# Reordered start-up loads, weight preparation folded into the first squeeze tile of each half, and output stores cut into four and paced

A Trainium2 kernel in raw Bass, reviewed for correctness before it was run.

## The reference

~~~python
import numpy as np
import jax
import jax.numpy as jnp
def _softmax(x, axis=-1):
    return jax.nn.softmax(x, axis=axis)
def _gelu(x):
    return jax.nn.gelu(x, approximate=True)
def _silu(x):
    return jax.nn.silu(x)
def _sigmoid(x):
    return jax.nn.sigmoid(x)
def _layernorm(x, axis=-1, eps=1e-05):
    m = jnp.mean(x, axis=axis, keepdims=True)
    v = jnp.var(x, axis=axis, keepdims=True)
    return (x - m) / jnp.sqrt(v + eps)
def _scatter_add(tgt, idx, src, axis=0):
    return tgt.at[idx].add(src)
def _segment_sum(src, seg, n):
    return jax.ops.segment_sum(src, seg, n)
kernel_name = 'mk_rec_standalone_d1_rec_r8_756f7b'
def setup_inputs(seed: int=0):
    np.random.seed(seed)
    _w = jnp.asarray
    def _rec_inputs():
        import jax
        import jax.numpy as jnp
        _rk = jax.random.key(seed)
        r_x = -7.10856e-05 + 0.999911 * jax.random.normal(jax.random.fold_in(_rk, 1), (512, 512, 64), jnp.float32)
        return r_x
    r_x = _rec_inputs()
    def _L0_rec_setup():
        import jax, jax.numpy as jnp
        import numpy as np
        B, DIM, C = (256, 512, 64)
        INTER = DIM // 4
        EPS = 1e-05
        key = jax.random.key(seed)
        ks = jax.random.split(key, 14)
        def n(k, shape, scale=0.05):
            return jax.random.normal(k, shape, dtype=jnp.float32) * scale
        return {'x': jax.random.normal(ks[0], (B, DIM, C), dtype=jnp.float32), 'W1': n(ks[1], (C, INTER, DIM)), 'b1': n(ks[2], (C, INTER)), 'g1': 1.0 + n(ks[3], (C, INTER)), 'be1': n(ks[4], (C, INTER)), 'm1': n(ks[5], (C, INTER)), 'v1': jax.random.uniform(ks[6], (C, INTER), dtype=jnp.float32, minval=0.5, maxval=1.5), 'W2': n(ks[7], (C, DIM, INTER)), 'b2': n(ks[8], (C, DIM)), 'g2': 1.0 + n(ks[9], (C, DIM)), 'be2': n(ks[10], (C, DIM)), 'm2': n(ks[11], (C, DIM)), 'v2': jax.random.uniform(ks[12], (C, DIM), dtype=jnp.float32, minval=0.5, maxval=1.5)}
    _L0_rec_all = _L0_rec_setup()
    _L0_rec_in = {k: v for k, v in _L0_rec_all.items() if k in ('W1', 'b1', 'g1', 'be1', 'm1', 'v1', 'W2', 'b2', 'g2', 'be2', 'm2', 'v2')}
    del _L0_rec_all
    return {'r_x': r_x, 'L0_rec_W1': _L0_rec_in['W1'], 'L0_rec_b1': _L0_rec_in['b1'], 'L0_rec_g1': _L0_rec_in['g1'], 'L0_rec_be1': _L0_rec_in['be1'], 'L0_rec_m1': _L0_rec_in['m1'], 'L0_rec_v1': _L0_rec_in['v1'], 'L0_rec_W2': _L0_rec_in['W2'], 'L0_rec_b2': _L0_rec_in['b2'], 'L0_rec_g2': _L0_rec_in['g2'], 'L0_rec_be2': _L0_rec_in['be2'], 'L0_rec_m2': _L0_rec_in['m2'], 'L0_rec_v2': _L0_rec_in['v2']}
def reference(r_x, L0_rec_W1, L0_rec_b1, L0_rec_g1, L0_rec_be1, L0_rec_m1, L0_rec_v1, L0_rec_W2, L0_rec_b2, L0_rec_g2, L0_rec_be2, L0_rec_m2, L0_rec_v2):
    import jax
    import jax.numpy as jnp
    def _L0_rec_ref(x, W1, b1, g1, be1, m1, v1, W2, b2, g2, be2, m2, v2):
        import jax, jax.numpy as jnp
        import numpy as np
        B, DIM, C = (256, 512, 64)
        INTER = DIM // 4
        EPS = 1e-05
        h = jnp.einsum('bdc,cid->bci', x, W1) + b1[None]
        h = (h - m1[None]) * (g1[None] * jax.lax.rsqrt(v1 + EPS)[None]) + be1[None]
        h = jax.nn.relu(h)
        y = jnp.einsum('bci,cdi->bcd', h, W2) + b2[None]
        y = (y - m2[None]) * (g2[None] * jax.lax.rsqrt(v2 + EPS)[None]) + be2[None]
        w = jax.nn.sigmoid(jnp.transpose(y, (0, 2, 1)))
        return w
    y = _L0_rec_ref(r_x, L0_rec_W1, L0_rec_b1, L0_rec_g1, L0_rec_be1, L0_rec_m1, L0_rec_v1, L0_rec_W2, L0_rec_b2, L0_rec_g2, L0_rec_be2, L0_rec_m2, L0_rec_v2)
    return y
_drawn_inputs = setup_inputs
def setup_inputs(seed=0):
    import zlib
    import numpy as np
    out = dict(_drawn_inputs(seed))
    spreads = {}
    factors = {'L0_rec_b1': 5.659,
     'L0_rec_g1': 4.965,
     'L0_rec_be1': 5.899,
     'L0_rec_m1': 5.697,
     'L0_rec_g2': 200.0,
     'L0_rec_be2': 24.268,
     'L0_rec_v2': 21.836}
    for name, (base, spread) in spreads.items():
        noise = np.random.default_rng([zlib.crc32(name.encode()), seed]).standard_normal(out[name].shape)
        drawn = base * np.exp(spread * noise) if base else spread * noise
        out[name] = jnp.asarray(drawn.astype(out[name].dtype))
    for name, factor in factors.items():
        out[name] = (out[name] * factor).astype(out[name].dtype)
    return out
~~~

## The kernel before

This version passed the check below.

~~~python
import concourse.bass as bass
from concourse import mybir
from contextlib import ExitStack
def squeeze_expand_gate_kernel(nc, x, W1, b1, g1, be1, m1, v1, W2, b2, g2, be2, m2, v2, out):
    fp32, bf16 = mybir.dt.float32, mybir.dt.bfloat16
    ALU = mybir.AluOpType
    ACT = mybir.ActivationFunctionType
    P = nc.NUM_PARTITIONS
    EPS = 1e-5
    B, D, C = x.shape
    I = W1.shape[1]
    assert I == P and D % P == 0
    HALVES = 2
    TILES = B // (HALVES * P)
    CHUNKS = D // P
    BANK = 512
    GC = BANK // P
    GROUPS = C // GC
    LAST_T, LAST_J, LAST_G = TILES - 1, CHUNKS - 1, GROUPS - 1
    assert TILES == 2
    LOT = 2
    LOTS = GROUPS // LOT
    RAW = 4
    PIECES = 4
    STORES = 2
    PAIRS = C // 2
    PARTS = 3
    MM_BANKS = 4
    N_PHASE = CHUNKS * TILES * GROUPS
    N_ITEMS = CHUNKS * GROUPS
    with ExitStack() as ctx:
        def sb(name, shape, dt=fp32):
            return ctx.enter_context(nc.sbuf_tensor(name, shape, dt))
        def sem(name):
            return ctx.enter_context(nc.semaphore(name))
        h = sb("h", [P, C, TILES * P])
        wt = sb("wt", [P, C * P])
        wt_c = wt[:, :].rearrange("p (c n) -> p c n", c=C)
        spread = sb("spread", [P, C * P])
        shifts = spread[:, :].rearrange("p (g d c) -> p g d c", g=GROUPS, c=GC)
        slots = [sb(f"slot{t}", [P, P, C]) for t in range(TILES)]
        turned = [sb(f"turned{s}", [P, GC, P]) for s in range(2)]
        raw = [sb(f"raw{s}", [P, LOT * GC, P]) for s in range(RAW)]
        ident = sb("ident", [P, P])
        ones_at = sb("ones_at", [PARTS * PAIRS, PAIRS], bf16)
        s1t = sb("s1t", [P, C])
        t1t = sb("t1t", [P, C])
        s2t = sb("s2t", [P, CHUNKS, PAIRS, 2])
        t2p = sb("t2p", [PARTS * PAIRS, 2, D], bf16)
        R1, R2 = C, PARTS * PAIRS
        E2 = 2 * D
        tmp1 = h[:, C - 4:C, :].rearrange("p c b -> p (c b)")
        assert 7 * I <= 4 * TILES * P and 7 * E2 + E2 // 2 <= C * P
        prm1 = [tmp1[0:R1, k * I:(k + 1) * I] for k in range(7)]
        prm2 = [spread[0:R2, k * E2:(k + 1) * E2] for k in range(7)]
        part_bf = spread[0:R2, 7 * E2:7 * E2 + E2 // 2].bitcast(bf16)
        scale1, shift1, scale2 = prm1[1], prm1[0], prm2[1]
        psum = [ctx.enter_context(nc.psum_tensor(f"bank{k}", [P, BANK], fp32)) for k in range(8)]
        mm_bank = psum[0:MM_BANKS]
        turn_bank = psum[4:6]
        prep_bank1, spread_bank1 = [psum[6]], [psum[7]]
        prep_bank2, spread_bank2 = [psum[6], psum[4]], [psum[7], psum[5]]
        ident_made = sem("ident_made")
        params_loaded = [sem(f"params{k}_loaded") for k in (1, 2)]
        dve_step = sem("dve_step")
        root_asked = sem("root_asked")
        root_done = sem("root_done")
        bn1_worked = sem("bn1_worked")
        bn2_worked = sem("bn2_worked")
        bn_turned = sem("bn_turned")
        bn1_ready = sem("bn1_ready")
        bn2_ready = sem("bn2_ready")
        x_loaded = [sem(f"x_loaded{t}") for t in range(TILES)]
        raw_loaded = [sem(f"raw_loaded{s}") for s in range(RAW)]
        raw_scaled = sem("raw_scaled")
        turn_made = sem("turn_made")
        turn_copied = sem("turn_copied")
        prep_made = sem("prep_made")
        prep_copied = sem("prep_copied")
        spread_made = sem("spread_made")
        spread_copied = sem("spread_copied")
        group_made = sem("group_made")
        group_taken = sem("group_taken")
        relu_done = sem("relu_done")
        sigm_done = sem("sigm_done")
        stored = [sem(f"stored{t}") for t in range(TILES)]
        def products(half, phase, j, t, g):
            return (TILES * GROUPS) * j + (N_PHASE * (2 * half + phase) + t * GROUPS + g + 1)
        def turns(half, j, t, g):
            return (TILES * GROUPS) * j + (N_PHASE * half + t * GROUPS + g + 1)
        def items(half, phase, j, g):
            return GROUPS * j + (N_ITEMS * (2 * half + phase) + g + 1)
        def lots(half, phase, j, q):
            return LOTS * j + (N_ITEMS // LOT * (2 * half + phase) + q + 1)
        def spreads(half, j, g):
            return GROUPS * j + (N_ITEMS * half + g + 1)
        block = ctx.enter_context(nc.Block())
        @block.sync
        def _(sp):
            def load_x(half, j, t, p):
                n = P // PIECES
                row = (half * TILES + t) * P
                sp.dma_start(slots[t][:, p * n:(p + 1) * n, :],
                             x[row:row + P, bass.ds(j * P + p * n, n), :]).then_inc(x_loaded[t], 16)
            def load_lot(half, phase, j, q):
                if type(j) is int and lots(half, phase, j, q) > RAW or type(j) is not int:
                    sp.wait_ge(prep_made, items(half, phase, j, LOT * (q - RAW) + LOT - 1))
                c = slice(q * LOT * GC, (q + 1) * LOT * GC)
                src = (W1[c, :, bass.ts(j, P)].rearrange("c i d -> i c d") if phase == 0 else
                       W2[c, bass.ts(j, P), :].rearrange("c d i -> d c i"))
                sp.dma_start(raw[q % RAW][:, :, :], src).then_inc(raw_loaded[q % RAW], 16)
            for q in range(RAW):
                load_lot(0, 0, 0, q)
            for p in range(PIECES):
                load_x(0, 0, 0, p)
                load_lot(0, 0, 0, RAW + p)
            for p in range(PIECES):
                load_x(0, 0, LAST_T, p)
            for half in range(HALVES):
                with sp.Fori(0, LAST_J) as j:
                    for q in range(RAW):
                        load_lot(half, 0, j + 1, q)
                    sp.wait_ge(turn_made, turns(half, j, 0, LAST_G))
                    for p in range(PIECES):
                        load_x(half, j + 1, 0, p)
                        load_lot(half, 0, j + 1, RAW + p)
                    sp.wait_ge(turn_made, turns(half, j, LAST_T, LAST_G))
                    for p in range(PIECES):
                        load_x(half, j + 1, LAST_T, p)
                with sp.Fori(0, CHUNKS) as k:
                    for q in range(LOTS):
                        load_lot(half, 1, k, q)
                if half < HALVES - 1:
                    for q in range(LOTS):
                        load_lot(half + 1, 0, 0, q)
                    for t in range(TILES):
                        sp.wait_ge(stored[t], 16 * STORES * CHUNKS * (half + 1))
                        for p in range(PIECES):
                            load_x(half + 1, 0, t, p)
        @block.gpsimd
        def _(pool):
            nc.gpsimd.memset(ident[:, :], 0.0).then_inc(ident_made, 1)
            pool.wait_ge(ident_made, 1)
            nc.gpsimd.affine_select(out=ident[:, :], in_=ident[:, :], compare_op=ALU.not_equal, fill=1.0,
                                    base=0, pattern=[[-1, P]], channel_multiplier=1).then_inc(ident_made, 1)
            def scale_lot(half, phase, j, q, scales):
                use = (LOTS // RAW) * (CHUNKS * (2 * half + phase)) + q // RAW + 1
                pool.wait_ge(raw_loaded[q % RAW], (16 * LOTS // RAW) * j + 16 * use)
                r = raw[q % RAW][:, :, :]
                nc.gpsimd.tensor_tensor(r, r, scales.unsqueeze(2).to_broadcast([P, LOT * GC, P]),
                                        ALU.mult).then_inc(raw_scaled, 1)
            pool.wait_ge(bn1_ready, 1)
            for half in range(HALVES):
                with pool.Fori(0, CHUNKS) as j:
                    for q in range(LOTS):
                        scale_lot(half, 0, j, q, s1t[:, q * LOT * GC:(q + 1) * LOT * GC])
                if half == 0:
                    pool.wait_ge(bn2_ready, 1)
                for k in range(CHUNKS):
                    for q in range(LOTS):
                        scale_lot(half, 1, k, q, s2t[:, k, :, :].rearrange("p c two -> p (c two)")
                                  [:, q * LOT * GC:(q + 1) * LOT * GC])
        @block.tensor
        def _(pe):
            def turn(half, j, t, g):
                if g == 0:
                    tiles = 16 * PIECES * (CHUNKS * half + 1)
                    pe.wait_ge(x_loaded[t], (16 * PIECES) * j + tiles)
                for c in range(GC):
                    tr = nc.tensor.transpose(turn_bank[g % 2][:, c * P:(c + 1) * P],
                                             slots[t][:, :, g * GC + c], ident[:, :])
                tr.then_inc(turn_made, 1)
            def prep(half, phase, j, g, banks):
                if g % LOT == 0:
                    pe.wait_ge(raw_scaled, lots(half, phase, j, g // LOT))
                if type(j) is not int or items(half, phase, j, g) > len(banks):
                    pe.wait_ge(prep_copied, items(half, phase, j, g - len(banks)))
                for c in range(GC):
                    tr = nc.tensor.transpose(banks[g % len(banks)][:, c * P:(c + 1) * P],
                                             raw[g // LOT % RAW][:, g % LOT * GC + c, :], ident[:, :])
                tr.then_inc(prep_made, 1)
            def spread_shifts(half, k, g, banks):
                if type(k) is not int or spreads(half, k, g) > len(banks):
                    pe.wait_ge(spread_copied, spreads(half, k, g - len(banks)))
                for n in range(GC // 2):
                    pair = g * GC // 2 + n
                    mm = nc.tensor.matmul(banks[g % len(banks)][:, n * 2 * P:(n + 1) * 2 * P],
                                          ones_at[:, pair:pair + 1].to_broadcast([R2, P]),
                                          t2p[:, :, bass.ts(k, P)], start=True, stop=True)
                mm.then_inc(spread_made, 1)
            def squeeze_tile(half, j, t, turn_next, between):
                for g in range(GROUPS):
                    if g < LAST_G:
                        turn(half, j, t, g + 1)
                    else:
                        turn_next()
                    pe.wait_ge(turn_copied, turns(half, j, t, g))
                    if t == 0:
                        pe.wait_ge(prep_copied, items(half, 0, j, g))
                    pe.wait_ge(group_taken, products(half, 0, j, t, g))
                    for c in range(GC):
                        mm = nc.tensor.matmul(mm_bank[g % MM_BANKS][:, c * P:(c + 1) * P],
                                              wt_c[:, g * GC + c, :], turned[g % 2][:, c, :],
                                              start=True, stop=True)
                    mm.then_inc(group_made, 1)
                    between(g)
            def expand_tile(half, k, t, between):
                pe.wait_ge(relu_done, GROUPS // 2 * (TILES * half + t + 1))
                for g in range(GROUPS):
                    if t == 0:
                        pe.wait_ge(prep_copied, items(half, 1, k, g))
                    pe.wait_ge(group_taken, products(half, 1, k, t, g))
                    for c in range(GC):
                        mm = nc.tensor.matmul(mm_bank[g % MM_BANKS][:, c * P:(c + 1) * P],
                                              h[:, g * GC + c, t * P:(t + 1) * P], wt_c[:, g * GC + c, :],
                                              start=True, stop=True)
                    mm.then_inc(group_made, 1)
                    between(g)
            def nothing(g=0):
                pass
            pe.wait_ge(ident_made, 2)
            pe.wait_ge(bn1_worked, 1)
            nc.tensor.transpose(mm_bank[0][:, 0:C], scale1, ident[0:R1, 0:R1])
            nc.tensor.transpose(mm_bank[0][:, C:2 * C], shift1, ident[0:R1, 0:R1]).then_inc(bn_turned, 1)
            for g in range(GROUPS):
                prep(0, 0, 0, g, prep_bank2)
            for half in range(HALVES):
                pe.wait_ge(prep_copied, items(half, 0, 0, LAST_G))
                if half > 0:
                    pe.wait_ge(spread_copied, spreads(half - 1, LAST_J, LAST_G))
                turn(half, 0, 0, 0)
                with pe.Fori(0, LAST_J) as j:
                    squeeze_tile(half, j, 0, lambda: turn(half, j, LAST_T, 0), nothing)
                    squeeze_tile(half, j, LAST_T, lambda: turn(half, j + 1, 0, 0),
                                 lambda g: prep(half, 0, j + 1, g, prep_bank1))
                if half == 0:
                    pe.wait_ge(bn2_worked, 1)
                    pe.wait_ge(group_taken, products(0, 0, LAST_J, 0, MM_BANKS - 1))
                    for k in range(CHUNKS):
                        for two in range(2):
                            n = 2 * k + two
                            tr = nc.tensor.transpose(mm_bank[MM_BANKS - 1][:, n * PAIRS:(n + 1) * PAIRS],
                                                     scale2[0:PAIRS, two * D + k * P:two * D + (k + 1) * P],
                                                     ident[0:PAIRS, 0:PAIRS])
                    tr.then_inc(bn_turned, 1)
                    pe.wait_ge(bn2_ready, 1)
                squeeze_tile(half, LAST_J, 0, lambda: turn(half, LAST_J, LAST_T, 0), nothing)
                def first_of_phase2(g):
                    prep(half, 1, 0, g, prep_bank1)
                    spread_shifts(half, 0, g, spread_bank1)
                squeeze_tile(half, LAST_J, LAST_T, nothing, first_of_phase2)
                pe.wait_ge(prep_copied, items(half, 1, 0, LAST_G))
                pe.wait_ge(spread_copied, spreads(half, 0, LAST_G))
                with pe.Fori(0, LAST_J) as k:
                    expand_tile(half, k, 0, nothing)
                    def next_of_phase2(g):
                        prep(half, 1, k + 1, g, prep_bank2)
                        spread_shifts(half, k + 1, g, spread_bank2)
                    expand_tile(half, k, LAST_T, next_of_phase2)
                expand_tile(half, LAST_J, 0, nothing)
                expand_tile(half, LAST_J, LAST_T, nothing if half == HALVES - 1 else
                            lambda g: prep(half + 1, 0, 0, g, prep_bank2))
        @block.scalar
        def _(act):
            for k, p in enumerate((b1, g1, be1, m1, v1)):
                act.dma_start(prm1[k], p).then_inc(params_loaded[0], 16)
            for k, p in enumerate((b2, g2, be2, m2, v2)):
                for part in range(PARTS):
                    act.dma_start(prm2[k][part * PAIRS:(part + 1) * PAIRS],
                                  p.rearrange("(c two) d -> c (two d)", two=2)).then_inc(params_loaded[1], 16)
            def root(layer, y):
                act.wait_ge(root_asked, layer)
                nc.scalar.activation(y, y, ACT.Sqrt).then_inc(root_done, 1)
            root(1, prm1[5])
            def copy_turned(half, j, t, g):
                act.wait_ge(turn_made, turns(half, j, t, g))
                nc.scalar.activation(turned[g % 2][:, :, :].rearrange("p c b -> p (c b)"),
                                     turn_bank[g % 2][:, :], ACT.Copy).then_inc(turn_copied, 1)
            def copy_prep(half, phase, j, g, banks):
                act.wait_ge(prep_made, items(half, phase, j, g))
                nc.scalar.activation(wt[:, g * BANK:(g + 1) * BANK], banks[g % len(banks)][:, :],
                                     ACT.Copy).then_inc(prep_copied, 1)
            def relu(half, t, g):
                act.wait_ge(group_taken, products(half, 0, LAST_J, t, g) + MM_BANKS)
                part = h[:, (g - 1) * GC:(g + 1) * GC, t * P:(t + 1) * P]
                nc.scalar.activation(part, part, ACT.Relu).then_inc(relu_done, 1)
            def sigmoid(half, k, t, g):
                act.wait_ge(group_taken, products(half, 1, k, t, g) + MM_BANKS)
                part = slots[t][:, :, (g - 1) * GC:(g + 1) * GC]
                nc.scalar.activation(part, part, ACT.Sigmoid).then_inc(sigm_done, 1)
            def turned_tile(half, j, t, turned_next, between):
                for g in range(GROUPS):
                    if g < LAST_G:
                        copy_turned(half, j, t, g + 1)
                    else:
                        turned_next()
                    between(g)
            def output_tile(half, k, t, between):
                for g in range(GROUPS):
                    between(g)
                    if g % 2 == 1 and g > 2:
                        sigmoid(half, k, t, g - 2)
                sigmoid(half, k, t, LAST_G)
                act.wait_ge(sigm_done, (GROUPS // 2 * TILES) * k + GROUPS // 2 * (TILES * CHUNKS * half + t + 1))
                n = P // STORES
                row = (half * TILES + t) * P
                for p in range(STORES):
                    act.dma_start(out[row:row + P, bass.ds(k * P + p * n, n), :],
                                  slots[t][:, p * n:(p + 1) * n, :]).then_inc(stored[t], 16)
            def nothing(g=0):
                pass
            for g in range(GROUPS):
                copy_prep(0, 0, 0, g, prep_bank2)
            for half in range(HALVES):
                def turned_chunk(j, with_root2=False):
                    turned_tile(half, j, 0, lambda: copy_turned(half, j, LAST_T, 0), nothing)
                    def next_of_phase1(g):
                        act.wait_ge(group_made, products(half, 0, j, LAST_T, g))
                        copy_prep(half, 0, j + 1, g, prep_bank1)
                        if with_root2 and g == 5:
                            root(2, prm2[5])
                    turned_tile(half, j, LAST_T, lambda: copy_turned(half, j + 1, 0, 0), next_of_phase1)
                copy_turned(half, 0, 0, 0)
                turned_chunk(0, with_root2=half == 0)
                with act.Fori(1, LAST_J) as j:
                    turned_chunk(j)
                def relus(t, g):
                    if g % 2 == 1 and g > 2:
                        relu(half, t, g - 2)
                    if g == LAST_G:
                        relu(half, t, g)
                def first_of_phase2(g):
                    act.wait_ge(group_made, products(half, 0, LAST_J, LAST_T, g))
                    copy_prep(half, 1, 0, g, prep_bank1)
                    relus(LAST_T, g)
                turned_tile(half, LAST_J, 0, lambda: copy_turned(half, LAST_J, LAST_T, 0), lambda g: relus(0, g))
                turned_tile(half, LAST_J, LAST_T, nothing, first_of_phase2)
                def next_of_phase2(g):
                    act.wait_ge(group_made, products(half, 1, k, LAST_T, g))
                    copy_prep(half, 1, k + 1, g, prep_bank2)
                def next_half(g):
                    act.wait_ge(group_made, products(half, 1, LAST_J, LAST_T, g))
                    copy_prep(half + 1, 0, 0, g, prep_bank2)
                with act.Fori(0, LAST_J) as k:
                    output_tile(half, k, 0, nothing)
                    output_tile(half, k, LAST_T, next_of_phase2)
                output_tile(half, LAST_J, 0, nothing)
                output_tile(half, LAST_J, LAST_T, nothing if half == HALVES - 1 else next_half)
            for t in range(TILES):
                act.wait_ge(stored[t], 16 * STORES * CHUNKS * HALVES)
        @block.vector
        def _(dve):
            steps = [0]
            def step(instruction):
                steps[0] += 1
                instruction.then_inc(dve_step, 1)
                dve.wait_ge(dve_step, steps[0])
            def add_group(half, j, t, g, base):
                dve.wait_ge(group_made, products(half, 0, j, t, g))
                nc.vector.tensor_tensor(h[:, g * GC:(g + 1) * GC, t * P:(t + 1) * P],
                                        mm_bank[g % MM_BANKS][:, :].rearrange("p (c b) -> p c b", c=GC),
                                        base, ALU.add).then_inc(group_taken, 1)
            def so_far(t, g):
                return h[:, g * GC:(g + 1) * GC, t * P:(t + 1) * P]
            def shift1_of(g):
                return t1t[:, g * GC:(g + 1) * GC].unsqueeze(2).to_broadcast([P, GC, P])
            def copy_shifts(half, k, g, banks):
                dve.wait_ge(spread_made, spreads(half, k, g))
                nc.vector.tensor_copy(shifts[:, g, :, :],
                                      banks[g % len(banks)][:, :].rearrange("p (c d) -> p d c", c=GC)
                                      ).then_inc(spread_copied, 1)
            def output_tile(half, k, t, spread_next):
                if type(k) is int and k == 0:
                    dve.wait_ge(turn_made, turns(half, LAST_J, t, LAST_G))
                else:
                    dve.wait_ge(stored[t], (16 * STORES) * k + 16 * STORES * CHUNKS * half)
                for g in range(GROUPS):
                    if t == 0:
                        dve.wait_ge(spread_copied, spreads(half, k, g))
                    dve.wait_ge(group_made, products(half, 1, k, t, g))
                    nc.vector.tensor_tensor(slots[t][:, :, g * GC:(g + 1) * GC],
                                            mm_bank[g % MM_BANKS][:, :].rearrange("p (c d) -> p d c", c=GC),
                                            shifts[:, g, :, :], ALU.add).then_inc(group_taken, 1)
                    if spread_next and g > 0:
                        dve.wait_ge(group_taken, products(half, 1, k, t, g - 1) + MM_BANKS)
                        copy_shifts(half, k + 1, g - 1, spread_bank2)
                if spread_next:
                    dve.wait_ge(group_taken, products(half, 1, k, t, LAST_G) + MM_BANKS)
                    copy_shifts(half, k + 1, LAST_G, spread_bank2)
            b, g_, be, m, v, y, w = prm1
            dve.wait_ge(params_loaded[0], 16 * 5)
            step(nc.vector.tensor_scalar(v, v, EPS, None, ALU.add))
            nc.vector.reciprocal(y, v).then_inc(root_asked, 1)
            dve.wait_ge(root_done, 1)
            step(nc.vector.tensor_tensor(w, y, y, ALU.mult))
            step(nc.vector.tensor_tensor(w, w, v, ALU.mult))
            step(nc.vector.tensor_scalar(w, w, -0.5, 1.5, ALU.mult, ALU.add))
            step(nc.vector.tensor_tensor(y, y, w, ALU.mult))
            step(nc.vector.tensor_tensor(g_, g_, y, ALU.mult))
            step(nc.vector.tensor_tensor(b, b, m, ALU.subtract))
            step(nc.vector.tensor_tensor(b, b, g_, ALU.mult))
            nc.vector.tensor_tensor(b, b, be, ALU.add).then_inc(bn1_worked, 1)
            dve.wait_ge(bn_turned, 1)
            nc.vector.tensor_copy(s1t[:, :], mm_bank[0][:, 0:C]).then_inc(bn1_ready, 1)
            nc.vector.tensor_copy(t1t[:, :], mm_bank[0][:, C:2 * C]).then_inc(bn1_ready, 1)
            dve.wait_ge(bn1_ready, 2)
            dve.sem_inc(group_taken, MM_BANKS)
            def layer2_step(n):
                b, g_, be, m, v, y, w = prm2
                quarter = E2 // 4
                if n == 0:
                    dve.wait_ge(params_loaded[1], 16 * 5 * PARTS)
                    step(nc.vector.tensor_scalar(v, v, EPS, None, ALU.add))
                if n < 4:
                    inv = nc.vector.reciprocal(y[:, n * quarter:(n + 1) * quarter], v[:, n * quarter:(n + 1) * quarter])
                    if n == 3:
                        inv.then_inc(root_asked, 1)
                elif n == 4:
                    dve.wait_ge(root_done, 2)
                    step(nc.vector.tensor_tensor(w, y, y, ALU.mult))
                elif n == 5:
                    step(nc.vector.tensor_tensor(w, w, v, ALU.mult))
                elif n == 6:
                    step(nc.vector.tensor_scalar(w, w, -0.5, 1.5, ALU.mult, ALU.add))
                elif n == 7:
                    step(nc.vector.tensor_tensor(y, y, w, ALU.mult))
                elif n == 8:
                    step(nc.vector.tensor_tensor(g_, g_, y, ALU.mult))
                elif n == 9:
                    step(nc.vector.tensor_tensor(b, b, m, ALU.subtract))
                elif n == 10:
                    step(nc.vector.tensor_tensor(b, b, g_, ALU.mult))
                elif n == 11:
                    step(nc.vector.tensor_tensor(b, b, be, ALU.add))
                elif n - 12 < PARTS:
                    rows = slice((n - 12) * PAIRS, (n - 11) * PAIRS)
                    step(nc.vector.tensor_copy(part_bf, b))
                    step(nc.vector.tensor_copy(t2p[rows].rearrange("p two d -> p (two d)"), part_bf[rows]))
                    step(nc.vector.tensor_tensor(b, b, part_bf, ALU.subtract))
                else:
                    dve.wait_ge(ident_made, 2)
                    for part in range(PARTS):
                        rows = slice(part * PAIRS, (part + 1) * PAIRS)
                        last = nc.vector.tensor_copy(ones_at[rows], ident[rows, rows])
                    last.then_inc(bn2_worked, 1)
            assert GROUPS >= 13 + PARTS
            for half in range(HALVES):
                for t in range(TILES):
                    for g in range(GROUPS):
                        add_group(half, 0, t, g, shift1_of(g))
                        if half == 0 and t == LAST_T:
                            layer2_step(g)
                with dve.Fori(1, LAST_J) as j:
                    for t in range(TILES):
                        for g in range(GROUPS):
                            add_group(half, j, t, g, so_far(t, g))
                if half == 0:
                    dve.wait_ge(bn_turned, 2)
                    nc.vector.tensor_copy(s2t[:, :, :, :].rearrange("p k c two -> p k two c"),
                                          mm_bank[MM_BANKS - 1][:, 0:CHUNKS * C].rearrange(
                                              "p (k two c) -> p k two c", k=CHUNKS, two=2)
                                          ).then_inc(bn2_ready, 1)
                else:
                    dve.wait_ge(group_taken, products(half - 1, 1, LAST_J, LAST_T, LAST_G) + MM_BANKS)
                for t in range(TILES):
                    for g in range(GROUPS):
                        add_group(half, LAST_J, t, g, so_far(t, g))
                        if t == LAST_T:
                            copy_shifts(half, 0, g, spread_bank1)
                for t in range(TILES):
                    output_tile(half, 0, t, t == LAST_T)
                with dve.Fori(1, LAST_J) as k:
                    for t in range(TILES):
                        output_tile(half, k, t, t == LAST_T)
                for t in range(TILES):
                    output_tile(half, LAST_J, t, False)
_INS = ["r_x", "L0_rec_W1", "L0_rec_b1", "L0_rec_g1", "L0_rec_be1", "L0_rec_m1", "L0_rec_v1",
        "L0_rec_W2", "L0_rec_b2", "L0_rec_g2", "L0_rec_be2", "L0_rec_m2", "L0_rec_v2"]
def kernel(**inputs):
    import numpy as _np
    import concourse.bacc as _bacc
    from concourse import mybir as _mybir
    from concourse.bass_utils import run_bass_kernel_spmd as _run
    nc = _bacc.Bacc("TRN2", target_bir_lowering=False, num_devices=1, dynamic_dma_scratch_size=1024)
    arrays, args = {}, []
    for name in _INS:
        a = _np.ascontiguousarray(inputs[name])
        arrays[name] = a
        args.append(nc.dram_tensor(name, a.shape, _mybir.dt.from_np(a.dtype), kind="ExternalInput").ap())
    shape = inputs["r_x"].shape
    args.append(nc.dram_tensor("out", shape, _mybir.dt.float32, kind="ExternalOutput").ap())
    squeeze_expand_gate_kernel(nc, *args)
    return _run(nc, [arrays], core_ids=[0]).results[0]["out"]
~~~

## The change

The change shortens the idle stretches at the start of the kernel and between its two halves. Only a lead of weight groups (`LEAD`, 4 in the first half and 8 in the second) is prepared before squeezing begins. The remaining groups are transposed and copied while tile 0 of the first chunk is already being multiplied, through `prep_bank0`. The loads are reordered to match, and each output tile is stored in four pieces, with most of tile 0's pieces spread over the next tile's work.

~~~diff
--- before.py
+++ after.py
@@ -21,9 +21,10 @@
     LOT = 2
     LOTS = GROUPS // LOT
     RAW = 4
     PIECES = 4
-    STORES = 2
+    STORES = 4
+    LEAD = (2 * LOT, RAW * LOT)
     PAIRS = C // 2
     PARTS = 3
     MM_BANKS = 4
     N_PHASE = CHUNKS * TILES * GROUPS
@@ -59,8 +60,9 @@
         mm_bank = psum[0:MM_BANKS]
         turn_bank = psum[4:6]
         prep_bank1, spread_bank1 = [psum[6]], [psum[7]]
         prep_bank2, spread_bank2 = [psum[6], psum[4]], [psum[7], psum[5]]
+        prep_bank0 = [psum[6], psum[7]]
         ident_made = sem("ident_made")
         params_loaded = [sem(f"params{k}_loaded") for k in (1, 2)]
         dve_step = sem("dve_step")
         root_asked = sem("root_asked")
@@ -108,14 +110,17 @@
                 c = slice(q * LOT * GC, (q + 1) * LOT * GC)
                 src = (W1[c, :, bass.ts(j, P)].rearrange("c i d -> i c d") if phase == 0 else
                        W2[c, bass.ts(j, P), :].rearrange("c d i -> d c i"))
                 sp.dma_start(raw[q % RAW][:, :, :], src).then_inc(raw_loaded[q % RAW], 16)
-            for q in range(RAW):
+            for q in range(2):
                 load_lot(0, 0, 0, q)
             for p in range(PIECES):
                 load_x(0, 0, 0, p)
-                load_lot(0, 0, 0, RAW + p)
+            for q in range(2, LOTS - 2):
+                load_lot(0, 0, 0, q)
             for p in range(PIECES):
+                if p >= PIECES - 2:
+                    load_lot(0, 0, 0, LOTS - PIECES + p)
                 load_x(0, 0, LAST_T, p)
             for half in range(HALVES):
                 with sp.Fori(0, LAST_J) as j:
                     for q in range(RAW):
@@ -130,11 +135,11 @@
                 with sp.Fori(0, CHUNKS) as k:
                     for q in range(LOTS):
                         load_lot(half, 1, k, q)
                 if half < HALVES - 1:
-                    for q in range(LOTS):
-                        load_lot(half + 1, 0, 0, q)
                     for t in range(TILES):
+                        for q in range(t * RAW, (t + 1) * RAW):
+                            load_lot(half + 1, 0, 0, q)
                         sp.wait_ge(stored[t], 16 * STORES * CHUNKS * (half + 1))
                         for p in range(PIECES):
                             load_x(half + 1, 0, t, p)
         @block.gpsimd
@@ -221,19 +226,25 @@
             pe.wait_ge(ident_made, 2)
             pe.wait_ge(bn1_worked, 1)
             nc.tensor.transpose(mm_bank[0][:, 0:C], scale1, ident[0:R1, 0:R1])
             nc.tensor.transpose(mm_bank[0][:, C:2 * C], shift1, ident[0:R1, 0:R1]).then_inc(bn_turned, 1)
-            for g in range(GROUPS):
-                prep(0, 0, 0, g, prep_bank2)
+            for g in range(LEAD[0]):
+                prep(0, 0, 0, g, prep_bank0)
             for half in range(HALVES):
-                pe.wait_ge(prep_copied, items(half, 0, 0, LAST_G))
+                def squeeze_chunk(j, rest_of_first):
+                    squeeze_tile(half, j, 0, lambda: turn(half, j, LAST_T, 0), rest_of_first)
+                    squeeze_tile(half, j, LAST_T, lambda: turn(half, j + 1, 0, 0),
+                                 lambda g: prep(half, 0, j + 1, g, prep_bank1))
+                def rest_of_first(g):
+                    if g + LEAD[half] < GROUPS:
+                        prep(half, 0, 0, g + LEAD[half], prep_bank0)
+                pe.wait_ge(prep_copied, items(half, 0, 0, LEAD[half] - 1))
                 if half > 0:
                     pe.wait_ge(spread_copied, spreads(half - 1, LAST_J, LAST_G))
                 turn(half, 0, 0, 0)
-                with pe.Fori(0, LAST_J) as j:
-                    squeeze_tile(half, j, 0, lambda: turn(half, j, LAST_T, 0), nothing)
-                    squeeze_tile(half, j, LAST_T, lambda: turn(half, j + 1, 0, 0),
-                                 lambda g: prep(half, 0, j + 1, g, prep_bank1))
+                squeeze_chunk(0, rest_of_first)
+                with pe.Fori(1, LAST_J) as j:
+                    squeeze_chunk(j, nothing)
                 if half == 0:
                     pe.wait_ge(bn2_worked, 1)
                     pe.wait_ge(group_taken, products(0, 0, LAST_J, 0, MM_BANKS - 1))
                     for k in range(CHUNKS):
@@ -257,10 +268,12 @@
                         prep(half, 1, k + 1, g, prep_bank2)
                         spread_shifts(half, k + 1, g, spread_bank2)
                     expand_tile(half, k, LAST_T, next_of_phase2)
                 expand_tile(half, LAST_J, 0, nothing)
-                expand_tile(half, LAST_J, LAST_T, nothing if half == HALVES - 1 else
-                            lambda g: prep(half + 1, 0, 0, g, prep_bank2))
+                def first_of_next_half(g):
+                    if half < HALVES - 1 and g < LEAD[half + 1]:
+                        prep(half + 1, 0, 0, g, prep_bank2)
+                expand_tile(half, LAST_J, LAST_T, first_of_next_half)
         @block.scalar
         def _(act):
             for k, p in enumerate((b1, g1, be1, m1, v1)):
                 act.dma_start(prm1[k], p).then_inc(params_loaded[0], 16)
@@ -301,30 +314,44 @@
                     if g % 2 == 1 and g > 2:
                         sigmoid(half, k, t, g - 2)
                 sigmoid(half, k, t, LAST_G)
                 act.wait_ge(sigm_done, (GROUPS // 2 * TILES) * k + GROUPS // 2 * (TILES * CHUNKS * half + t + 1))
+            def store(half, k, t, p):
                 n = P // STORES
                 row = (half * TILES + t) * P
+                act.dma_start(out[row:row + P, bass.ds(k * P + p * n, n), :],
+                              slots[t][:, p * n:(p + 1) * n, :]).then_inc(stored[t], 16)
+            def output_chunk(half, k, between, paced):
+                output_tile(half, k, 0, nothing)
+                for p in range(1 if paced else STORES):
+                    store(half, k, 0, p)
+                def between_and_store(g):
+                    between(g)
+                    if paced and g % 3 == 2 and g // 3 + 1 < STORES:
+                        store(half, k, 0, g // 3 + 1)
+                output_tile(half, k, LAST_T, between_and_store)
                 for p in range(STORES):
-                    act.dma_start(out[row:row + P, bass.ds(k * P + p * n, n), :],
-                                  slots[t][:, p * n:(p + 1) * n, :]).then_inc(stored[t], 16)
+                    store(half, k, LAST_T, p)
             def nothing(g=0):
                 pass
-            for g in range(GROUPS):
-                copy_prep(0, 0, 0, g, prep_bank2)
+            for g in range(LEAD[0]):
+                copy_prep(0, 0, 0, g, prep_bank0)
             for half in range(HALVES):
-                def turned_chunk(j, with_root2=False):
-                    turned_tile(half, j, 0, lambda: copy_turned(half, j, LAST_T, 0), nothing)
+                def turned_chunk(j, rest_of_first, with_root2=False):
+                    turned_tile(half, j, 0, lambda: copy_turned(half, j, LAST_T, 0), rest_of_first)
                     def next_of_phase1(g):
                         act.wait_ge(group_made, products(half, 0, j, LAST_T, g))
                         copy_prep(half, 0, j + 1, g, prep_bank1)
                         if with_root2 and g == 5:
                             root(2, prm2[5])
                     turned_tile(half, j, LAST_T, lambda: copy_turned(half, j + 1, 0, 0), next_of_phase1)
+                def rest_of_first(g):
+                    if g + LEAD[half] < GROUPS:
+                        copy_prep(half, 0, 0, g + LEAD[half], prep_bank0)
                 copy_turned(half, 0, 0, 0)
-                turned_chunk(0, with_root2=half == 0)
+                turned_chunk(0, rest_of_first, with_root2=half == 0)
                 with act.Fori(1, LAST_J) as j:
-                    turned_chunk(j)
+                    turned_chunk(j, nothing)
                 def relus(t, g):
                     if g % 2 == 1 and g > 2:
                         relu(half, t, g - 2)
                     if g == LAST_G:
@@ -337,16 +364,15 @@
                 turned_tile(half, LAST_J, LAST_T, nothing, first_of_phase2)
                 def next_of_phase2(g):
                     act.wait_ge(group_made, products(half, 1, k, LAST_T, g))
                     copy_prep(half, 1, k + 1, g, prep_bank2)
-                def next_half(g):
-                    act.wait_ge(group_made, products(half, 1, LAST_J, LAST_T, g))
-                    copy_prep(half + 1, 0, 0, g, prep_bank2)
+                def first_of_next_half(g):
+                    if half < HALVES - 1 and g < LEAD[half + 1]:
+                        act.wait_ge(group_made, products(half, 1, LAST_J, LAST_T, g))
+                        copy_prep(half + 1, 0, 0, g, prep_bank2)
                 with act.Fori(0, LAST_J) as k:
-                    output_tile(half, k, 0, nothing)
-                    output_tile(half, k, LAST_T, next_of_phase2)
-                output_tile(half, LAST_J, 0, nothing)
-                output_tile(half, LAST_J, LAST_T, nothing if half == HALVES - 1 else next_half)
+                    output_chunk(half, k, next_of_phase2, paced=True)
+                output_chunk(half, LAST_J, first_of_next_half, paced=False)
             for t in range(TILES):
                 act.wait_ge(stored[t], 16 * STORES * CHUNKS * HALVES)
         @block.vector
         def _(dve):
~~~

## The check

The check is the build for the chip, then a run in the instruction-level simulator with its race detector on. The run must end, and the outputs must be finite and agree with the reference within bounds. The ways it can end:

A. it passes
B. a data race: two accesses to the same memory (SBUF, PSUM or DRAM) that nothing orders, a PSUM bank conflict among them
C. a semaphore race: a wait that different increments can meet, or an increment or clear that is not ordered with a wait and can change what the wait sees
D. deadlock or hang: instructions wait on each other for ever, whether the build finds the cycle, the simulator stops, or the run times out
E. NaN or inf turns up in an output or on the way
F. wrong values: finite, but they differ from the reference by more than the check allows
G. a read of memory that was never written or still holds another tile's data, or an access out of bounds
H. the build refuses the kernel: no space, an operand or instruction that the hardware rules do not allow, or a check of the builder such as low-precision accumulation
I. the chip stops the program with an error

## The review, before the run

Sizes: `GROUPS` 16, `LOTS` 8, `RAW` 4, `CHUNKS` 4, `TILES` 2, `LEAD` (4, 8).

**Start-up load order against PE (least trusted).** SP now issues lots 0, 1, then x0, lots 2–5, x1 pieces 0 and 1, lot 6, piece 2, lot 7, piece 3.
- Lots 4 to 7 wait for `prep_made` 2, 4, 6 and 8.
- The lead preps 0–3 need only lots 0 and 1, and they release lots 4 and 5.
- Prep 5 runs after group 1 of tile 0 and needs x0 and lot 2, both already issued. It releases lot 6.
- Prep 7 runs after group 3 and releases lot 7. Lots 6 and 7 are first used by preps 12 and 14, at groups 8 and 10.
- x1 is first needed by `turn(half, j, LAST_T, 0)` at group 15. No cycle.

**Half boundary on SP.** Lots 0–3 of half 1 wait for `prep_made` 122 to 128, reached in chunk 2 of the expand phase.
- `stored[0]` must reach 16·4·4 = 256. ACT issues tile 0's last four stores unpaced, before it starts the last tile.
- Lots 4–7 wait for 130 to 136, which are the eight lead preps in the last expand tile.
- `stored[1]` follows from ACT before its first `copy_turned` of half 1. No cycle.

**PE and ACT interleave.** PE at group g does turn g+1, the matmul of g, then prep g+LEAD. ACT does `copy_turned` g+1, then `copy_prep` g+LEAD, the same order. Prep n waits for copy n−2, which ACT makes two iterations earlier. The matmul of group g in tile 0 still waits on `prep_copied`, `items(half, 0, j, g)`.

**PSUM banks.** `prep_bank0` is banks 6 and 7, while the turns own 4 and 5 and the matmuls 0–3.
- In half 1, preps 0–7 use banks 6 and 4. Waiting for `items(half, 0, 0, LEAD[half] - 1)` = 136 frees bank 4 before the first turn.
- Prep 8 reuses bank 6 after copy 6. Prep 9 takes bank 7, whose last shift read is covered by `spreads(half - 1, LAST_J, LAST_G)` = 64.
- The first `spread_shifts` of half 0 writes bank 7 without its own wait. By then PE has waited for `prep_copied` far past item 15, so ACT's reads are finished.
- Prep of chunk 1 on `prep_bank1` waits for all 16 copies. ACT and PE choose the same bank list for every item.

**`wt` overwrite in half 1.** Groups 8–15 lose the explicit `group_made` wait. ACT has already run `sigmoid(half, k, t, LAST_G)`, whose `group_taken` wait implies that DVE saw the last expand group. `prep_made` also comes from later in PE order. Safe.

**`raw` slots.** Each slot keeps its load order q, q+4. A reload waits for the transposes of the previous lot, and these follow the scaling. Safe.

**Stores.** The pieces are 32 wide. The paced calls fire at g = 2, 5 and 8 for p = 1, 2 and 3; g = 11 and 14 fail `g // 3 + 1 < STORES`. With p = 0 issued earlier, that makes four per tile and chunk.
- In every chunk after the first of a half, DVE waits for 64k + 256·half before rewriting `slots[t]`. Later stores cannot meet that wait early, because they depend on DVE's new data.
- The final total is 512 and matches ACT's last wait.
- The paced stores come after tile 0's `sigm_done` wait, and tile 1's sigmoids touch only `slots[1]`. Safe.

**Loops.** PE now runs chunk 0 unrolled and `Fori(1, LAST_J)` after it. The products, turns and items formulas take the absolute j, so counts are unchanged. DVE and ACT were already split that way.

**Layer-2 root.** ACT waits at g == 5 of the last tile. DVE asks at g == 3 and blocks at g == 4, when PE may run up to group 8. No cycle.

**Closures, space, numerics.** `k` and `half` are used while bound, `nothing` exists before its first call, no SBUF or PSUM is added, and the arithmetic is the same.

Chances: A 93%, B 2%, C 1%, D 2%, E 0.3%, F 0.5%, G 0.4%, H 0.7%, I 0.1%.

Forecast: A.

## The result

The version passed the check.

## Which parts matter

Each of these was run through the same check:

- the change without its part at lines 225 to 235 (from `for g in range(GROUPS):`) of the kernel before: read memory that it had not written, or went out of bounds ("RuntimeError: Attempt to read data for psum tensor bank7 (id: 8) accessed memory that's uninitialized")

## Why

**Bank choice in weight preparation (the part a run tests).** `prep` on PE writes `banks[g % len(banks)]` and `copy_prep` on ACT reads `banks[g % len(banks)]`. `prep_made` and `prep_copied` carry only counts, so nothing but the matching list argument makes both engines mean the same bank. The new code passes `prep_bank0`, banks 6 and 7, on both sides for the first four items and in both `rest_of_first` functions.

The run without the PE part shows the slip. PE then keeps `prep_bank2`, so item 1 goes to bank 4. ACT takes item 1 from `prep_bank0`, which is bank 7. The wait for `prep_made` 2 is met, and ACT reads a bank that nothing has written. The message names `bank7`. By the code a cycle lay behind it: PE's prep 6 would wait for `prep_copied` 5, and ACT, after four copies, would wait for the first turn, which stands later in PE order. That was not reached.

**Why banks 6 and 7.** Preparation now overlaps the turns, which own banks 4 and 5. Bank 4 from `prep_bank2` would put weights into a bank that the turns use. In half 1 the lead of eight does use banks 6 and 4, before that half's first turn. `pe.wait_ge(prep_copied, items(half, 0, 0, LEAD[half] - 1))` waits for 136 and so frees bank 4. Bank 7 is freed by the wait for `spread_copied` 64.

**SP order at start-up.** With a lead of four, prep 5 runs only after group 1 of tile 0, and `turn` at g == 0 needs all four pieces of x0. Lot 6 waits for `prep_made` 6, that is prep 5. The new order issues lots 0 and 1, which wait for nothing, then all of x0 and then lots 2 to 5, so SP does not block in front of x0. The old interleaving put `load_lot(0, 0, 0, RAW + p)` after each piece, so lot 6 stood before piece 3. SP would have waited there for PE, and PE for the piece: a deadlock under the new `LEAD` (not run).

**`wt` in half 1.** Copies 0 to 7 wait for `group_made` of the same expand group. Copies 8 to 15 have no such wait. They come after ACT's `sigmoid(half, k, t, LAST_G)`, which waits until DVE has taken the last expand group. DVE takes it only after the matmul that read `wt`. Copying all sixteen in the last expand tile without the `group_made` wait would have left the order to `prep_made` alone, which PE raises later in its own program order than that matmul (not run).

**Stores.** Pieces 1 to 3 of a paced tile 0 fire at g = 2, 5 and 8, with piece 0 issued earlier: four per tile and chunk. In every chunk after the first of a half, DVE waits for 64·k + 256·half before it rewrites the slot, and SP waits for 256 before loading the next half. Both use `STORES`. Three stores per tile and chunk instead of four would have left a wait short and hung (not run).

**Not settled.** The one run with a part left out failed at its first wrong bank. It says nothing of SP order, store pacing or the `wt` overwrite. Those rest on the code and on the full version passing under the race detector. Whether the change saves time is not shown.

## On a chip

The Trainium skill's PSUM page says that two engines in one bank and quadrant at once raise an error instead of stalling; the hand-overs of banks 4, 6 and 7 go through completion semaphores in the code, so they do not rest on simulated timing. No chip run is shown, and neither is any gain in speed.

## The review in hindsight

The forecast was right. The deciding steps were two. The line "ACT and PE choose the same bank list for every item" is the property that the run with the PE part left out breaks. The start-up trace set lots 4 to 7 against `prep_made` 2, 4, 6 and 8 and found x0 already issued before any blocked lot. The `wt` paragraph also found the order that replaces the removed `group_made` wait, instead of assuming it. No real flaw shows.

The bank line states its conclusion without listing the call sites. A reader checking it needs, besides the unchanged call sites, the three places on each engine where the squeeze weights of chunk 0 are prepared: the lead loop, `rest_of_first` and `first_of_next_half`.

## What to carry to other kernels

When a producer and a consumer each compute the buffer index from their own argument, and the semaphore carries only a count, compare the buffer list at every pair of call sites. The run with one side left out kept a valid count and still read a PSUM bank that had never been written. When preparation moves from ahead of a phase into it, list which buffers that phase already owns, and check again what each blocked load now waits for.
